# A change to a kernel

A Trainium2 kernel in raw Bass. Each change is traced through the code before it is run; then its result is given, and at the end why.

## The inputs

From the reference program:

~~~python
kernel_name = 'mk_gps_d1_gnn_r8_9a852e'
~~~

The reference program's inputs, by name, type and shape:

~~~text
x: float32 [6250, 512]
src: int32 [100000]
dst: int32 [100000]
L0_gnn_W_self: float32 [512, 512]
L0_gnn_W_neigh: float32 [512, 512]
L0_gnn_bias: float32 [512]
L0_gnn_gamma: float32 [512]
L0_gnn_beta: float32 [512]
L0_mix_norm_gamma: float32 [512]
L0_mix_w_qkv: float32 [1536, 512]
L0_mix_w_out: float32 [512, 512]
L0_mix_out_gamma: float32 [512]
L0_ffn_Wg: float32 [512, 8]
L0_ffn_bg: float32 [8]
L0_ffn_W1: float32 [8, 512, 256]
L0_ffn_b1: float32 [8, 256]
L0_ffn_W2: float32 [8, 256, 512]
L0_ffn_b2: float32 [8, 512]
~~~

## The kernel

This version passes the check below. Parts that the changes do not touch are left out, as marked.

~~~python
# ... lines 1 to 5 stand in the diff
F32, F16, I32 = mybir.dt.float32, mybir.dt.float16, mybir.dt.int32
ALU = mybir.AluOpType
ACT = mybir.ActivationFunctionType
AX = mybir.AxisListType
MAX_ALL = bass.bass_isa.ReduceOp.max
P = 128
N_NODES, DIM = 6250, 512
N_EDGES = 100000
HEADS, HEAD_DIM = 8, 64
PAIRS = HEADS // 2
EXPERTS, HIDDEN = 8, 256
EPS = 1e-5
TILES = -(-N_NODES // P)
# ... lines 19 to 21 left out
KC = DIM // P
GROUP = 2
GROUPS = -(-N_EDGES // (GROUP * P)) + 1
G_PART = 98
G_BLOCKS = GROUPS // G_PART
ENTRIES = 441
EDGE_COLS = GROUP * (GROUPS + 1)
PER_CHUNK = ENTRIES // CHUNKS
PER_STEP = 8
RING = 3
XS = 2048.0
BIG = 1e30
X1W = 528
# ... lines 35 to 42 stand in the diff
        ctx.callback(self.clear)
    def clear(self):
        if self.named:
            self.nc.clear_and_free_semaphores(self.named)
            self.nc.all_engine_barrier()
    def sb(self, name, shape, dtype=F32):
        return self.ctx.enter_context(self.nc.sbuf_tensor(f"{self.stage}_{name}", shape, dtype))
    def ps(self, name, shape, dtype=F32):
        return self.ctx.enter_context(self.nc.psum_tensor(f"{self.stage}_{name}", shape, dtype))
    def sem(self, name):
        self.named.append(self.nc.alloc_semaphore(name=f"{self.stage}_{name}"))
        return self.named[-1]
    def sems(self, name, n):
        return [self.sem(f"{name}{i}") for i in range(n)]
def flat(ap):
    return ap.rearrange("p a b -> p (a b)")
def bcast(ap, n):
    return ap.unsqueeze(2).to_broadcast([ap.shape[0], ap.shape[1], n])
def wait_past(eng, sem, count):
    if not (isinstance(count, int) and count <= 0):
        eng.wait_ge(sem, count)
# ... lines 64 to 67 left out
def in_turn(eng, total, unroll, lag, body):
    for t in range(unroll):
        body(t, t)
    with eng.Fori(1, total // unroll) as c:
        for i in range(unroll):
            body(unroll * c + i, i)
    for t in range(total, total + lag):
        body(t, t % unroll)
def stage(total, t, lag):
    at = t - lag
    return at if not isinstance(t, int) or 0 <= at < total else None
def count_before(t, i):
    return t if i == 0 else t - 1
class Chain:
    def __init__(self, eng, sem, n, t):
        self.eng, self.sem, self.n, self.t, self.k = eng, sem, n, t, 0
    def __call__(self, ins):
        self.k += 1
        assert self.k <= self.n
        ins.then_inc(self.sem, 1)
        self.eng.wait_ge(self.sem, self.n * self.t + self.k)
def power_of_two(dve, link, out, biggest, one_over, tmp_i):
    link(dve.tensor_scalar(out, biggest, 1e-30, None, ALU.max))
# ... lines 91 to 96 stand in the diff
        x = m.sb("x", [P, CHUNK, DIM])
        xn = m.sb("xn", [P, CHUNK, DIM])
        halves = m.sb("halves", [P, CHUNK, 2, DIM], F16)
        stats = m.sb("stats", [P, CHUNK, 6])
        mv = m.sb("mv", [P, CHUNK, 2])
# ... lines 102 to 111 left out
        wmax = m.sb("wmax", [P, 1])
        wall = m.sb("wall", [P, 1])
        wscale = m.sb("wscale", [P, 1])
        wbits = m.sb("wbits", [P, 1], I32)
        unscale = m.sb("unscale", [P, 1])
# ... lines 117 to 129 stand in the diff
        oob = m.sb("oob", [P, (EXPERTS * BUCKET + P) // P], I32)
        psum_c = m.ps("psum_c", [P, 512])
        psum_e = [m.ps(f"psum_e{i}", [1, 512]) for i in range(3)]
        x_in, stored = m.sems("x_in", CHUNK), m.sems("stored", CHUNK)
        w_in, e_in, oob_st = m.sem("w_in"), m.sem("e_in"), m.sem("oob_st")
        x_free, stat_ok, mv_ok, veps_ok, sd_ok, inv_ok, scale_ok = (m.sem(s) for s in (
            "x_free", "stat_ok", "mv_ok", "veps_ok", "sd_ok", "inv_ok", "scale_ok"))
        hi_ok, lo_ok = m.sem("hi_ok"), m.sem("lo_ok")
        made, link_ok, wmax_ok, wall_ok = m.sem("made"), m.sem("link_ok"), m.sem("wmax_ok"), m.sem("wall_ok")
        split_ok, spare = m.sem("split_ok"), m.sem("spare")
        cnt_ok, prefix_ok, holds_ok, ent_ok = m.sem("cnt_ok"), m.sem("prefix_ok"), m.sem("holds_ok"), m.sem("ent_ok")
        var2_ok, sd2_ok = m.sem("var2_ok"), m.sem("sd2_ok")
        block = ctx.enter_context(nc.Block())
        @block.sync
        def _(sp):
# ... lines 145 to 168 left out
        def _(pool):
# ... lines 170 to 185 left out
            pool.affine_select(out=K.pad_bias[:, :], in_=K.pad_bias[:, :], compare_op=ALU.is_gt, fill=-BIG,
                               base=N_NODES, pattern=[[-P, TILES]], channel_multiplier=-1).then_inc(made, 1)
# ... lines 188 to 201 left out
        def _(act):
            def tiles(c):
                act.wait_ge(veps_ok, c + 1)
                act.activation(sd[:, :], veps[:, :], ACT.Sqrt).then_inc(sd_ok, 1)
                act.wait_ge(scale_ok, c + 1)
                for i in range(CHUNK):
                    wait_past(act, stored[i], 16 * c)
                    act.activation(xn[:, i, :], x[:, i, :], ACT.Identity, bias=shift[:, i:i + 1],
                                   scale=scale[:, i:i + 1]).then_inc(x_free, 1)
                    act.wait_ge(x_free, CHUNK * c + i + 1)
                    act.copy(halves[:, i, 0, :], xn[:, i, :]).then_inc(hi_ok, 1)
            chunks(act, tiles)
            act.wait_ge(var2_ok, 1)
            act.activation(sd_all[:, :], inv_all[:, :], ACT.Sqrt).then_inc(sd2_ok, 1)
        @block.tensor
        def _(pe):
            pe.wait_ge(made, 11)
            pe.wait_ge(cnt_ok, 1)
            pe.matmul(psum_c[0:G_PART, 0:G_BLOCKS], K.upper[0:G_PART, 0:G_PART], gcount[:, :], start=True, stop=True)
# ... lines 221 to 230 stand in the diff
            done = [0]
            def link(ins):
                done[0] += 1
                ins.then_inc(link_ok, 1)
                dve.wait_ge(link_ok, done[0])
            def edge_tables():
                dve.wait_ge(e_in, 48)
                dve.wait_ge(made, 11)
                link(dve.tensor_copy(K.dst[:, :], dst_i[:, :]))
                link(dve.memset(K.ent[:, :, :], 0))
# ... lines 241 to 273 stand in the diff
                    link(dve.tensor_scalar(wq[:, k, :], wq[:, k, :], gam[:, k:k + 1], None, ALU.mult))
                dve.tensor_reduce(wmax[:, :], flat(wq[:, :, :]), AX.X, ALU.max,
                                  apply_absolute_value=True).then_inc(wmax_ok, 1)
            def weights_split():
                dve.wait_ge(wall_ok, 1)
                power_of_two(dve, link, wscale[:, :], wall[:, :], unscale[:, :], wbits[:, :])
                link(dve.tensor_scalar(flat(K.wq_hi[:, :, :]), flat(wq[:, :, :]), wscale[:, :], None, ALU.mult))
                dve.scalar_tensor_tensor(out=flat(K.wq_lo[:, :, :]), in0=flat(wq[:, :, :]), scalar=wscale[:, :],
                                         in1=flat(K.wq_hi[:, :, :]), op0=ALU.mult, op1=ALU.subtract).then_inc(split_ok, 1)
            def tiles(c):
# ... lines 284 to 287 left out
                dve.sem_inc(spare, 1)
# ... lines 289 to 321 left out
def aggregate(nc, K, D):
    with ExitStack() as ctx:
        m = Memory(nc, ctx, "aggregate")
        rows = m.sb("rows", [P, RING, GROUP, 2 * DIM], F16)
        picks = m.sb("picks", [P, RING, GROUP, P], F16)
        cols = m.sb("cols", [P, RING, GROUP], I32)
# ... lines 328 to 335 left out
        rq, pad_bias = m.sb("rq", [P, CHUNK]), m.sb("pad_bias", [P, CHUNK])
# ... lines 337 to 341 left out
        ag = [m.ps(f"ag{i}", [P, DIM]) for i in range(2)]
        dg = m.ps("dg", [P, 512])
# ... lines 344 to 346 left out
        gathered, col_ok, picks_ok, ag_ok, acc_ok = (m.sem(s) for s in (
            "gathered_x", "col_ok", "picks_ok", "ag_ok", "acc_ok"))
        g_in = K.g_in
        spare = m.sem("spare")
        xr_in, tp_ok, xt_ok = m.sem("xr_in"), m.sem("tp_ok"), m.sem("xt_ok")
# ... lines 352 to 356 left out
        block = ctx.enter_context(nc.Block())
        @block.sync
        def _(sp):
            def chunk(c):
                for i in range(CHUNK):
                    t = CHUNK * c + i
                    wait_past(sp, tp_ok, t)
                    sp.dma_start(flat(xrow[:, :, :]), D["table"][bass.ds(t * P, P), :]).then_inc(xr_in, 16)
                    if i > 0:
                        sp.wait_ge(q_done, t)
                        sp.dma_start(D["q"][bass.ds((t - 1) * P, P), :], flat(q[:, :, :])).then_inc(q_st, 16)
                sp.wait_ge(q_done, CHUNK * c + CHUNK)
                sp.dma_start(D["q"][bass.ds((CHUNK * c + CHUNK - 1) * P, P), :], flat(q[:, :, :])).then_inc(q_st, 16)
            chunks(sp, chunk)
            sp.wait_ge(q_st, 16 * TILES)
        @block.gpsimd
        def _(pool):
            pool.memset(vbuf[:, :, :, P:P + 1], 1.0).then_inc(ones_ok, 1)
            def chunk(c):
                for e in range(PER_CHUNK):
                    n, slot = PER_CHUNK * c + e, e % RING
                    group = pool.value_load(K.ent[0:1, 0, bass.ds(n, 1)], min_val=0, max_val=EDGE_COLS - GROUP)
                    wait_past(pool, ag_ok, n - RING + 1)
                    pool.tensor_copy(cols[:, slot, :], K.src[:, bass.ds(group, GROUP)]).then_inc(col_ok, 1)
                    pool.wait_ge(col_ok, n + 1)
                    pool.sem_inc(spare, 1)
                    for u in range(GROUP):
                        pool.indirect_dma_start(rows[:, slot, u, :], None, D["table"],
                                                bass.IndirectOffsetOnAxis(ap=cols[:, slot, u:u + 1], axis=0)
                                                ).then_inc(g_in[slot], 16)
            chunks(pool, chunk)
        @block.tensor
        def _(pe):
            def entry(c, e):
                n, slot = PER_CHUNK * c + e, e % RING
                pe.wait_ge(g_in[slot], 16 * GROUP * (PER_CHUNK // RING * c + e // RING + 1))
                pe.wait_ge(picks_ok, n + 1)
                wait_past(pe, acc_ok, n if e == 0 else n - 1)
                for u in range(GROUP):
                    for h in range(2):
                        pe.matmul(ag[e % 2][:, :], picks[:, slot, u, :], rows[:, slot, u, h * DIM:(h + 1) * DIM],
                                  start=(u == 0 and h == 0), stop=(u == GROUP - 1 and h == 1))
                for u in range(GROUP):
                    mm = pe.matmul(dg[:, e % 2:e % 2 + 1], picks[:, slot, u, :], K.ones16[:, :],
                                   start=(u == 0), stop=(u == GROUP - 1))
                mm.then_inc(ag_ok, 1)
# ... lines 403 to 490 left out
        def _(dve):
            def pick(c, e):
                n, slot = PER_CHUNK * c + e, e % RING
                col = dve.value_load(K.ent[0:1, 0, bass.ds(n, 1)], min_val=0, max_val=EDGE_COLS - GROUP)
                win = dve.value_load(K.ent[0:1, 1, bass.ds(n, 1)], min_val=0, max_val=TILES - 1)
                wait_past(dve, ag_ok, n - RING + 1)
                for u in range(GROUP):
                    ins = dve.tensor_scalar(picks[:, slot, u, :], K.iota16[:, :], K.dst[:, bass.ds(col + u, 1)],
                                            K.base[:, bass.ds(win, 1)], ALU.subtract, ALU.is_equal)
                ins.then_inc(picks_ok, 1)
            def take(c, e):
                n = PER_CHUNK * c + e
                win = dve.value_load(K.ent[0:1, 1, bass.ds(n, 1)], min_val=0, max_val=TILES - 1)
                wait_past(dve, acc_ok, n)
                dve.wait_ge(ag_ok, n + 1)
                acc = flat(K.acc[:, bass.ds(win, 1), :])
                dve.tensor_tensor(acc, acc, ag[e % 2][:, :], ALU.add)
                deg = K.deg[:, bass.ds(win, 1)]
                dve.tensor_tensor(deg, deg, dg[:, e % 2:e % 2 + 1], ALU.add).then_inc(acc_ok, 1)
                pick(c, e + 1) if e < PER_CHUNK - 1 else pick(c + 1, 0)
            def chunk(c):
# ... lines 512 to 542 left out
                dve.tensor_copy(K.m_old[:, :], m_new[:, :]).then_inc(m_chain, 1)
                for p in range(PAIRS):
                    ins = dve.tensor_scalar(diag[:, p, :], K.ident[:, :], m_new[:, p:p + 1], None, ALU.mult)
                ins.then_inc(diag_ok, 1)
# ... lines 547 to 549 left out
                for i in range(CHUNK):
                    dve.tensor_tensor(kbuf[:, i, :], kbuf[:, i, :], bank_b[:, :], ALU.subtract).then_inc(k_less, 1)
                    if i < 4:
                        take(c, e1 + 3 + i)
                dve.wait_ge(decay_ok, c + 1)
                dve.wait_ge(ct_ok, c + 1)
                for p in range(PAIRS):
                    ins = dve.scalar_tensor_tensor(out=K.context[:, p, :], in0=K.context[:, p, :],
                                                   scalar=decay[:, p:p + 1], in1=ct[p // 2][:, p % 2, :],
                                                   op0=ALU.mult, op1=ALU.add)
# ... lines 560 to 565 stand in the diff
        w32 = m.sb("w32", [P, 2, KC, DIM])
        wo = m.sb("wo", [P, KC, DIM])
        wmax, wall, wscale = m.sb("wmax", [P, 1]), m.sb("wall", [P, 1]), m.sb("wscale", [P, 1])
        wbits = m.sb("wbits", [P, 1], I32)
        k_inv = m.sb("k_inv", [P, PAIRS])
# ... lines 571 to 574 left out
        w_in, o_in, v_in = m.sem("w_in"), m.sem("o_in"), m.sem("v_in")
        link_ok, wmax_ok, wall_ok = m.sem("link_ok"), m.sem("wmax_ok"), m.sem("wall_ok")
        heads_ok, tp_ok, heads_t_ok, c2_ok, c2_in = (m.sem(s) for s in ("heads_ok", "tp_ok", "heads_t_ok", "c2_ok", "c2_in"))
        block = ctx.enter_context(nc.Block())
        @block.sync
        def _(sp):
            sp.dma_start(w32[:, 0, :, :], D["w_self"]).then_inc(w_in, 16)
            sp.dma_start(w32[:, 1, :, :], D["w_neigh"]).then_inc(w_in, 16)
            sp.dma_start(wo[:, :, :], D["w_out"]).then_inc(o_in, 16)
            for i, name in enumerate(("bias", "gamma", "beta", "out_gamma")):
                sp.dma_start(K.vec[:, i, :], D[name].to_broadcast([P, DIM])).then_inc(v_in, 16)
            sp.dma_start(K.wg[:, :, :], D["w_gate"]).then_inc(v_in, 16)
            sp.dma_start(K.bg[:, :], D["b_gate"].to_broadcast([P, EXPERTS])).then_inc(v_in, 16)
            sp.wait_ge(v_in, 96)
        @block.gpsimd
        def _(pool):
            pool.wait_ge(wmax_ok, 1)
            pool.partition_all_reduce(wall[:, :], wmax[:, :], P, MAX_ALL).then_inc(wall_ok, 1)
        @block.tensor
        def _(pe):
            pe.wait_ge(heads_ok, 1)
            for p in range(PAIRS):
                mm = pe.transpose(tp[:, p, :], heads[:, p, :], K.ident[:, :])
            mm.then_inc(tp_ok, 1)
            pe.wait_ge(heads_t_ok, 1)
            pe.wait_ge(o_in, 16)
            for p in range(PAIRS):
                mm = pe.matmul(c2[p][:, :], heads_t[:, p, :], wo[:, p, :], start=True, stop=True)
            mm.then_inc(c2_ok, 1)
        @block.scalar
        def _(act):
            act.wait_ge(tp_ok, 1)
            act.copy(heads_t[:, :, :], tp[:, :, :]).then_inc(heads_t_ok, 1)
            act.wait_ge(c2_ok, 1)
            for p in range(PAIRS):
                act.copy(K.c2[:, p, :], c2[p][:, :]).then_inc(c2_in, 1)
        @block.vector
        def _(dve):
            done = [0]
            def link(ins):
                done[0] += 1
                ins.then_inc(link_ok, 1)
                dve.wait_ge(link_ok, done[0])
# ... lines 618 to 639 left out
def mix(nc, K, D):
    with ExitStack() as ctx:
# ... lines 642 to 653 left out
        logit, top, hot = m.sb("logit", [P, EXPERTS]), m.sb("top", [P, 1]), m.sb("hot", [P, EXPERTS])
        place, slot_f = m.sb("place", [P, EXPERTS]), m.sb("slot_f", [P, 1])
        slots, ids = m.sb("slots", [P, 1], I32), m.sb("ids", [P, 1], I32)
        tpx, tpm = m.ps("tpx", [P, 2 * KC, P], F16), m.ps("tpm", [P, 2 * KC, P], F16)
        tpq, tpy = m.ps("tpq", [P, KC, P]), m.ps("tpy", [P, KC, P])
# ... lines 659 to 668 stand in the diff
        def _(sp):
            def load(t):
                wait_past(sp, S.tpx_ok, t)
                sp.dma_start(flat(xrow[:, :, :]), D["table"][bass.ds(t * P, P), :]).then_inc(S.xr_in, 16)
                wait_past(sp, S.tpq_ok, t)
                sp.dma_start(flat(qrow[:, :, :]), D["q"][bass.ds(t * P, P), :]).then_inc(S.q_in, 16)
            def body(t, i):
                if (a := stage(TILES, t, 0)) is not None:
                    load(a)
                if (a := stage(TILES, t, LAG_GO)) is not None:
                    wait_past(sp, S.sum_ok, a)
                    sp.dma_start(xres[:, :], D["x"][bass.ds(a * P, P), :]).then_inc(S.xres_in, 16)
                if (a := stage(TILES, t, LAG_TAIL)) is not None:
                    sp.wait_ge(S.hot_ok, a + 1)
                    sp.dma_start(D["x1"][bass.ds(a * P, P), :], x1[:, (i - LAG_TAIL) % CHUNK, :]).then_inc(S.x1_st, 16)
            in_turn(sp, TILES, CHUNK, LAG_TAIL, body)
            sp.wait_ge(S.x1_st, 16 * TILES)
        @block.gpsimd
        def _(pool):
            def body(t, i):
# ... lines 689 to 704 left out
        def _(pe):
            def body(t, i):
                tile, go, tail = (stage(TILES, t, n) for n in (0, LAG_GO, LAG_TAIL))
                if tail is not None:
                    pe.wait_ge(S.y_ok, tail + 1)
                    wait_past(pe, S.y_t_ok, tail)
                    for k in range(KC):
                        mm = pe.transpose(tpy[:, k, :], y[:, (i - LAG_TAIL) % CHUNK, k, :], K.ident[:, :])
                    mm.then_inc(S.tpy_ok, 1)
                if tile is not None:
                    pe.wait_ge(S.xr_in, 16 * (tile + 1))
                    wait_past(pe, S.x_t_ok, tile)
                    for k in range(2 * KC):
                        mm = pe.transpose(tpx[:, k, :], xrow[:, k, :], K.ident16[:, :])
# ... lines 719 to 721 left out
                    for k in range(KC):
                        mm = pe.transpose(tpq[:, k, :], qrow[:, k, :], K.ident[:, :])
                    mm.then_inc(S.tpq_ok, 1)
                if tail is not None:
                    pe.wait_ge(S.y_t_ok, tail + 1)
                    wait_past(pe, S.slot_ok, tail)
                    for k in range(KC):
                        mm = pe.matmul(lg, y_t[:, k, :], K.wg[:, k, :], start=(k == 0), stop=(k == KC - 1))
                    mm.then_inc(S.lg_ok, 1)
                if go is not None:
# ... lines 732 to 737 left out
                    for j, (src, w, a, half, k) in enumerate(todo):
                        mm = pe.matmul(g[:, :], src[:, b, a + k, :], half[:, w, k, :], start=(j == 0),
# ... lines 740 to 790 left out
        def _(dve):
# ... lines 792 to 794 left out
            def body(t, i):
# ... lines 796 to 819 left out
                if go is not None:
# ... lines 821 to 846 left out
                    dve.tensor_scalar(x1[:, n, DIM:DIM + 1], mv1[:, 1:2], EPS, None, ALU.add).then_inc(S.var1_ok, 1)
                    dve.wait_ge(S.sd1_ok, go + 1)
                    link(dve.reciprocal(x1[:, n, DIM:DIM + 1], sd1[:, :]))
                    dve.scalar_tensor_tensor(out=x1[:, n, DIM + 1:DIM + 2], in0=mv1[:, 0:1], scalar=-1.0,
                                             in1=x1[:, n, DIM:DIM + 1], op0=ALU.mult, op1=ALU.mult).then_inc(S.norm1_ok, 1)
                if tail is not None:
                    link = Chain(dve, S.chain_d, 4, tail)
                    dve.wait_ge(S.rank_ok, tail + 1)
                    wait_past(dve, S.ids_st, 16 * tail)
# ... lines 856 to 858 left out
                    dve.tensor_copy(slots[:, :], slot_f[:, :])
                    dve.tensor_scalar(ids[:, :], K.node[:, :], 0.0, None, ALU.add)
                    link(dve.tensor_scalar(K.node[:, :], K.node[:, :], float(P), None, ALU.add))
                    dve.tensor_tensor(K.run[:, :], K.run[:, :], total, ALU.add).then_inc(S.slot_ok, 1)
                    dve.wait_ge(S.slot_ok, tail + 1)
# ... lines 864 to 870 stand in the diff
        b1, b2 = m.sb("b1", [P, 2, EXPERTS]), m.sb("b2", [P, EXPERTS, DIM])
        e_row, e_int = m.sb("e_row", [1, 6, EXPERTS]), m.sb("e_int", [1, EXPERTS], I32)
        t_in, t_val = m.sb("t_in", [1, XT, EXPERTS]), m.sb("t_val", [1, 2, XT, EXPERTS])
        t_sum = m.sb("t_sum", [1, 3, XT])
        lots = m.sb("lots", [1, 2, XT], I32)
        idx = m.sb("idx", [P, U], I32)
        rows, out = m.sb("rows", [P, U, X1W]), m.sb("out", [P, U, DIM])
        y, y_t = m.sb("y", [P, 2, KC, P]), m.sb("y_t", [P, 2, KC, P])
        h, h_t, f = m.sb("h", [P, 2, HIDDEN]), m.sb("h_t", [P, 2, 2, P]), m.sb("f", [P, DIM])
        ex, score = m.sb("ex", [P, EXPERTS]), m.sb("score", [P, U])
        tpy = [m.ps(f"tpy{i}", [P, KC, P]) for i in range(2)]
# ... lines 882 to 890 stand in the diff
            return t // U + 1 if isinstance(t, int) else (t - i) // U + 1
        @block.sync
        def _(sp):
            sp.dma_start(w1[:, :, :, :], D["w1"]).then_inc(S.w_in, 16)
            sp.dma_start(w2[:, :, :, :], D["w2"]).then_inc(S.w_in, 16)
            sp.dma_start(b1[:, :, :], D["b1"]).then_inc(S.b_in, 16)
            sp.dma_start(flat(b2[:, :, :]), D["b2"].to_broadcast([P, EXPERTS * DIM])).then_inc(S.b_in, 16)
            sp.wait_ge(S.lots_ok, 1)
            def round_(c):
                for i in range(U):
                    t = U * c + i
                    at = sp.value_load(lots[0:1, 1, bass.ds(t, 1)], min_val=0, max_val=EXPERTS * BUCKET)
                    wait_past(sp, out_st[i], 16 * c)
                    sp.sem_inc(S.gone, 1)
                    sp.dma_start(idx[:, i:i + 1], D["perm"][bass.ds(at, P), :]).then_inc(idx_in[i], 16)
            round_(0)
            with sp.Fori(1, XT // U) as c:
                round_(c)
        @block.gpsimd
        def _(pool):
            pool.memset(rows[:, :, :], 0.0).then_inc(S.cleared, 1)
            pool.wait_ge(S.cleared, 1)
            def round_(c):
                for i in range(U):
                    pool.wait_ge(idx_in[i], 16 * (c + 1))
                    pool.sem_inc(S.spare, 1)
                    pool.indirect_dma_start(rows[:, i, :], None, D["x1"],
                                            bass.IndirectOffsetOnAxis(ap=idx[:, i:i + 1], axis=0),
                                            bounds_check=ROWS - 1, oob_is_err=False).then_inc(rows_in[i], 16)
# ... lines 920 to 923 left out
            def scatter(t, j):
                pool.wait_ge(S.out_ok, t + 1)
                pool.sem_inc(S.spare, 1)
                pool.indirect_dma_start(D["out"], bass.IndirectOffsetOnAxis(ap=idx[:, j:j + 1], axis=0), out[:, j, :],
                                        None, bounds_check=ROWS - 1, oob_is_err=False).then_inc(out_st[j], 16)
            round_(0)
            with pool.Fori(1, XT // U) as c:
                round_(c)
            for t in range(XT - 5, XT):
                scatter(t, t % U)
            for i in range(U):
                pool.wait_ge(out_st[i], 16 * (XT // U))
# ... lines 936 to 950 stand in the diff
                    for k in range(KC):
# ... lines 952 to 966 stand in the diff
                    for k in range(2):
                        mm = pe.matmul(fp[b][:, :], h_t[:, b, k, :], flat(w2[:, bass.ds(e, 1), k, :]), start=(k == 0),
                                       stop=(k == 1))
# ... lines 970 to 990 stand in the diff
                                   bias=rows[:, i, DIM + 1:DIM + 2], scale=rows[:, i, DIM:DIM + 1]).then_inc(S.y_ok, 1)
# ... lines 992 to 998 stand in the diff
            def link(ins):
                done[0] += 1
                ins.then_inc(S.link_ok, 1)
                dve.wait_ge(S.link_ok, done[0])
            count, tiles, first, after, value, e_num = (e_row[:, k, :] for k in range(6))
# ... lines 1004 to 1024 left out
            link(dve.tensor_reduce(t_sum[:, 1, :], t_val[:, 1, :, :], AX.X, ALU.add))
            link(dve.tensor_reduce(t_sum[:, 2, :], t_val[:, 0, :, :], AX.X, ALU.add))
            link(dve.tensor_tensor(t_sum[:, 0, :], t_sum[:, 0, :], K.pos[0:1, 0:XT], ALU.mult))
            link(dve.tensor_scalar(t_sum[:, 0, :], t_sum[:, 0, :], float(P), float(EXPERTS * BUCKET), ALU.mult, ALU.add))
            link(dve.tensor_tensor(lots[:, 1, :], t_sum[:, 0, :], t_sum[:, 1, :], ALU.add))
            dve.tensor_copy(lots[:, 0, :], t_sum[:, 2, :]).then_inc(S.lots_ok, 1)
# ... lines 1031 to 1041 stand in the diff
                    for k in range(2):
# ... lines 1043 to 1050 stand in the diff
                    dve.tensor_tensor(f[:, :], fp[b][:, :], flat(b2[:, bass.ds(e, 1), :]), ALU.add).then_inc(S.f_ok, 1)
                    dve.wait_ge(S.f_ok, a + 1)
                    if not (isinstance(a, int) and a < U):
# ... lines 1054 to 1082 stand in the diff
            K.c2, K.vec = m2.sb("c2", [P, PAIRS, DIM]), m2.sb("vec", [P, 4, DIM])
            K.wg, K.bg, K.falling = m2.sb("wg", [P, KC, EXPERTS]), m2.sb("bg", [P, EXPERTS]), m2.sb("falling", [P, EXPERTS])
            K.unscale = m2.sb("unscale", [P, 1])
            fold(nc, K, D)
            mix(nc, K, D)
        acc_held.close()
        experts(nc, K, D)
def lay_out(a):
    def rows(w):
# ... lines 1092 to 1095 left out
    src = np.zeros(edges, np.int32)
    src[:N_EDGES] = a["src"]
    dst = np.full(edges, -1, np.int32)
# ... lines 1099 to 1126 left out
    D = {k: nc.dram_tensor(f"in_{k}", v.shape, mybir.dt.from_np(v.dtype), kind="ExternalInput").ap()
         for k, v in arrays.items()}
    for k, s, d in (("table", (ROWS, 2 * DIM), F16), ("q", (ROWS, DIM), F32), ("perm", (EXPERTS * BUCKET + P, 1), I32),
                    ("x1", (ROWS, X1W), F32)):
        D[k] = nc.dram_tensor(f"dram_{k}", s, d, kind="Internal").ap()
# ... lines 1132 to 1135 left out
~~~

## The check

Each version is built for the chip and then run in the instruction-level simulator with its race detector on. The run must end, and the outputs must be finite and agree with the reference within bounds. A version can fail by a data race, a semaphore race, a deadlock, NaN or inf, wrong values, a read of memory that it has not written, or a refusal by the build. The simulator fills memory that was never written with NaN and refuses most reads of bytes that still belong to an earlier tile. The race detector takes semaphore waits and drains, with what follows from them, as order. Queue order serves between TensorE's matmuls and transposes, except in the row-tile case below; on another engine it does not order a compute instruction's write after an earlier compute instruction's read, whatever the distance. It also counts as data races, when nothing orders them, two engines on one PSUM bank and 32-partition quadrant, reads included; two matmuls from different row tiles of one tiling mode into one bank and quadrant; and two Pool instructions in which different Q7 cores both read or both write the same 16 partitions, the cores being counted from each operand's start partition. A wait on an engine's compute instruction covers its earlier compute instructions. Most reads of SBUF or PSUM bytes last written under another tensor's name are refused, padding included.

## Change 1, to the kernel above

~~~diff
--- before.py
+++ after.py
@@ -1,5 +1,4 @@
 from contextlib import ExitStack
-from types import SimpleNamespace
 import numpy as np
 import concourse.bass as bass
 import concourse.mybir as mybir
@@ -35,8 +34,11 @@
 BUCKET = ROWS
 XT = ROWS // P + EXPERTS - 1
 UNROLL = 8
+ROUNDS = 44
 assert CHUNKS * CHUNK == TILES and G_PART * G_BLOCKS == GROUPS and PER_CHUNK * CHUNKS == ENTRIES
 assert GROUPS + TILES - 1 <= ENTRIES
+class Names:
+    pass
 class Memory:
     def __init__(self, nc, ctx, stage):
         self.nc, self.ctx, self.stage, self.named = nc, ctx, stage, []
@@ -91,6 +93,24 @@
     link(dve.tensor_scalar(tmp_i, out.bitcast(I32), 0x7F800000, None, ALU.bitwise_and))
     link(dve.tensor_scalar(one_over, tmp_i.bitcast(F32), 2.0 ** -14, None, ALU.mult))
     link(dve.reciprocal(out, one_over))
+def entry_groups(dve, link, K, begun, holds):
+    for b in range(G_BLOCKS):
+        link(dve.tensor_scalar(begun[:, :], K.pos[0:G_PART, 0:ENTRIES], K.gstart[:, b:b + 1], None, ALU.is_ge))
+        ins = dve.scalar_tensor_tensor(out=holds[:, b, :], in0=K.pos[0:G_PART, 0:ENTRIES], scalar=K.gend[:, b:b + 1],
+                                       in1=begun[:, :], op0=ALU.is_lt, op1=ALU.mult)
+        if b < G_BLOCKS - 1:
+            link(ins)
+    return ins
+def entry_sums(pe, K, psum_e, holds):
+    for r in range(3):
+        for b in range(G_BLOCKS):
+            mm = pe.matmul(psum_e[r][:, 0:ENTRIES], K.lhs[:, r, b:b + 1], holds[:, b, :],
+                           start=(b == 0), stop=(b == G_BLOCKS - 1))
+    return mm
+def entry_values(dve, link, K, psum_e, wrow):
+    link(dve.tensor_scalar(K.ent[:, 0, 0:ENTRIES], psum_e[0][:, 0:ENTRIES], float(GROUPS), float(GROUP), ALU.add, ALU.mult))
+    link(dve.tensor_tensor(wrow[:, :], psum_e[2][:, 0:ENTRIES], K.pos[0:1, 0:ENTRIES], ALU.mult))
+    link(dve.tensor_tensor(K.ent[:, 1, 0:ENTRIES], psum_e[1][:, 0:ENTRIES], wrow[:, :], ALU.add))
 def normalize(nc, K, D):
     with ExitStack() as ctx:
         m = Memory(nc, ctx, "normalize")
@@ -117,13 +137,9 @@
         dst_i = m.sb("dst_i", [P, EDGE_COLS], I32)
         dst_g = m.sb("dst_g", [G_PART, G_BLOCKS, GROUP * P], I32)
         gwin = m.sb("gwin", [G_PART, 2, G_BLOCKS], I32)
-        gfirst = m.sb("gfirst", [G_PART, G_BLOCKS])
         gcount = m.sb("gcount", [G_PART, G_BLOCKS])
         glast = m.sb("glast", [G_PART, G_BLOCKS])
-        gstart = m.sb("gstart", [G_PART, G_BLOCKS])
-        gend = m.sb("gend", [G_PART, G_BLOCKS])
         before = m.sb("before", [G_PART, G_BLOCKS])
-        lhs = m.sb("lhs", [G_PART, 3, G_BLOCKS])
         begun = m.sb("begun", [G_PART, ENTRIES])
         holds = m.sb("holds", [G_PART, G_BLOCKS, ENTRIES])
         wrow = m.sb("wrow", [1, ENTRIES])
@@ -221,10 +237,7 @@
             pe.matmul(psum_c[0:G_PART, G_BLOCKS:2 * G_BLOCKS], K.ones[0:G_PART, 0:G_PART], gcount[:, :],
                       start=True, stop=True).then_inc(prefix_ok, 1)
             pe.wait_ge(holds_ok, 1)
-            for r in range(3):
-                for b in range(G_BLOCKS):
-                    mm = pe.matmul(psum_e[r][:, 0:ENTRIES], lhs[:, r, b:b + 1], holds[:, b, :],
-                                   start=(b == 0), stop=(b == G_BLOCKS - 1))
+            mm = entry_sums(pe, K, psum_e, holds)
             mm.then_inc(ent_ok, 1)
         @block.vector
         def _(dve):
@@ -241,33 +254,30 @@
                 link(dve.tensor_reduce(gwin[:, 0, :], dst_g[:, :, :], AX.X, ALU.min))
                 link(dve.tensor_reduce(gwin[:, 1, :], dst_g[:, :, :], AX.X, ALU.max))
                 link(dve.tensor_scalar(gwin[:, :, :], gwin[:, :, :], 7, None, ALU.arith_shift_right))
-                link(dve.tensor_copy(gfirst[:, :], gwin[:, 0, :]))
+                link(dve.tensor_copy(K.gfirst[:, :], gwin[:, 0, :]))
                 link(dve.tensor_copy(glast[:, :], gwin[:, 1, :]))
-                link(dve.tensor_tensor(gcount[:, :], glast[:, :], gfirst[:, :], ALU.subtract))
+                link(dve.tensor_tensor(gcount[:, :], glast[:, :], K.gfirst[:, :], ALU.subtract))
                 dve.tensor_scalar(gcount[:, :], gcount[:, :], 1.0, None, ALU.add).then_inc(cnt_ok, 1)
                 dve.wait_ge(prefix_ok, 1)
                 link(dve.memset(before[:, 0:1], 0.0))
                 for b in range(1, G_BLOCKS):
                     link(dve.tensor_tensor(before[:, b:b + 1], before[:, b - 1:b],
                                            psum_c[0:G_PART, G_BLOCKS + b - 1:G_BLOCKS + b], ALU.add))
-                link(dve.tensor_tensor(gstart[:, :], before[:, :], psum_c[0:G_PART, 0:G_BLOCKS], ALU.add))
-                link(dve.tensor_tensor(gend[:, :], gstart[:, :], gcount[:, :], ALU.add))
-                link(dve.tensor_copy(lhs[:, 0, :], K.part[0:G_PART, :]))
-                link(dve.tensor_tensor(lhs[:, 1, :], gfirst[:, :], gstart[:, :], ALU.subtract))
-                link(dve.memset(lhs[:, 2, :], 1.0))
-                for b in range(G_BLOCKS):
-                    link(dve.tensor_scalar(begun[:, :], K.pos[0:G_PART, 0:ENTRIES], gstart[:, b:b + 1], None, ALU.is_ge))
-                    ins = dve.scalar_tensor_tensor(out=holds[:, b, :], in0=K.pos[0:G_PART, 0:ENTRIES],
-                                                   scalar=gend[:, b:b + 1], in1=begun[:, :],
-                                                   op0=ALU.is_lt, op1=ALU.mult)
-                    if b < G_BLOCKS - 1:
-                        link(ins)
+                link(dve.tensor_tensor(K.gstart[:, :], before[:, :], psum_c[0:G_PART, 0:G_BLOCKS], ALU.add))
+                link(dve.tensor_tensor(K.gend[:, :], K.gstart[:, :], gcount[:, :], ALU.add))
+                link(dve.tensor_copy(K.lhs[:, 0, :], K.part[0:G_PART, :]))
+                link(dve.tensor_tensor(K.lhs[:, 1, :], K.gfirst[:, :], K.gstart[:, :], ALU.subtract))
+                link(dve.memset(K.lhs[:, 2, :], 1.0))
+                ins = entry_groups(dve, link, K, begun, holds)
                 ins.then_inc(holds_ok, 1)
                 dve.wait_ge(ent_ok, 1)
-                link(dve.tensor_scalar(K.ent[:, 0, 0:ENTRIES], psum_e[0][:, 0:ENTRIES], float(GROUPS), float(GROUP),
-                                       ALU.add, ALU.mult))
-                link(dve.tensor_tensor(wrow[:, :], psum_e[2][:, 0:ENTRIES], K.pos[0:1, 0:ENTRIES], ALU.mult))
-                link(dve.tensor_tensor(K.ent[:, 1, 0:ENTRIES], psum_e[1][:, 0:ENTRIES], wrow[:, :], ALU.add))
+                entry_values(dve, link, K, psum_e, wrow)
+                link(dve.tensor_tensor(before[:, 0:1], before[:, G_BLOCKS - 1:G_BLOCKS],
+                                       psum_c[0:G_PART, 2 * G_BLOCKS - 1:2 * G_BLOCKS], ALU.add))
+                link(dve.tensor_scalar(wrow[:, 0:ROUNDS], K.pos[0:1, 1:ROUNDS + 1], float(ENTRIES), before[0:1, 0:1],
+                                       ALU.mult, ALU.is_lt))
+                link(dve.tensor_reduce(glast[0:1, 0:1], wrow[:, 0:ROUNDS], AX.X, ALU.add))
+                link(dve.tensor_copy(K.rounds[:, :], glast[0:1, 0:1]))
             def weights_max():
                 dve.wait_ge(w_in, 32)
                 for k in range(KC):
@@ -560,6 +570,87 @@
                 ins.then_inc(ct_done, 1)
             pick(0, 0)
             chunks(dve, chunk)
+def next_round(nc, K, D):
+    with ExitStack() as ctx:
+        m = Memory(nc, ctx, "list")
+        begun, holds = m.sb("begun", [G_PART, ENTRIES]), m.sb("holds", [G_PART, G_BLOCKS, ENTRIES])
+        wrow = m.sb("wrow", [1, ENTRIES])
+        psum_e = [m.ps(f"psum_e{i}", [1, 512]) for i in range(3)]
+        link_ok, holds_ok, ent_ok = m.sem("link_ok"), m.sem("holds_ok"), m.sem("ent_ok")
+        block = ctx.enter_context(nc.Block())
+        @block.tensor
+        def _(pe):
+            pe.wait_ge(holds_ok, 1)
+            entry_sums(pe, K, psum_e, holds).then_inc(ent_ok, 1)
+        @block.vector
+        def _(dve):
+            done = [0]
+            def link(ins):
+                done[0] += 1
+                ins.then_inc(link_ok, 1)
+                dve.wait_ge(link_ok, done[0])
+            link(dve.tensor_scalar(K.gstart[:, :], K.gstart[:, :], -float(ENTRIES), None, ALU.add))
+            link(dve.tensor_scalar(K.gend[:, :], K.gend[:, :], -float(ENTRIES), None, ALU.add))
+            link(dve.tensor_tensor(K.lhs[:, 1, :], K.gfirst[:, :], K.gstart[:, :], ALU.subtract))
+            entry_groups(dve, link, K, begun, holds).then_inc(holds_ok, 1)
+            dve.wait_ge(ent_ok, 1)
+            entry_values(dve, link, K, psum_e, wrow)
+    with ExitStack() as ctx:
+        m = Memory(nc, ctx, "further")
+        rows, picks = m.sb("rows", [P, GROUP, 2 * DIM], F16), m.sb("picks", [P, GROUP, P], F16)
+        cols = m.sb("cols", [P, GROUP], I32)
+        ag, dg = m.ps("ag", [P, DIM]), m.ps("dg", [P, 512])
+        g_in, col_ok, picks_ok, ag_ok, acc_ok, spare = (m.sem(s) for s in (
+            "g_in", "col_ok", "picks_ok", "ag_ok", "acc_ok", "spare"))
+        block = ctx.enter_context(nc.Block())
+        @block.gpsimd
+        def _(pool):
+            def entry(n):
+                group = pool.value_load(K.ent[0:1, 0, bass.ds(n, 1)], min_val=0, max_val=EDGE_COLS - GROUP)
+                wait_past(pool, ag_ok, n)
+                pool.tensor_copy(cols[:, :], K.src[:, bass.ds(group, GROUP)]).then_inc(col_ok, 1)
+                pool.wait_ge(col_ok, n + 1)
+                pool.sem_inc(spare, 1)
+                for u in range(GROUP):
+                    pool.indirect_dma_start(rows[:, u, :], None, D["table"],
+                                            bass.IndirectOffsetOnAxis(ap=cols[:, u:u + 1], axis=0)).then_inc(g_in, 16)
+            entry(0)
+            with pool.Fori(1, ENTRIES) as n:
+                entry(n)
+        @block.tensor
+        def _(pe):
+            def entry(n):
+                pe.wait_ge(g_in, 16 * GROUP * (n + 1))
+                pe.wait_ge(picks_ok, n + 1)
+                wait_past(pe, acc_ok, n)
+                for u in range(GROUP):
+                    for h in range(2):
+                        pe.matmul(ag[:, :], picks[:, u, :], rows[:, u, h * DIM:(h + 1) * DIM],
+                                  start=(u == 0 and h == 0), stop=(u == GROUP - 1 and h == 1))
+                for u in range(GROUP):
+                    mm = pe.matmul(dg[:, 0:1], picks[:, u, :], K.ones16[:, :], start=(u == 0), stop=(u == GROUP - 1))
+                mm.then_inc(ag_ok, 1)
+            entry(0)
+            with pe.Fori(1, ENTRIES) as n:
+                entry(n)
+        @block.vector
+        def _(dve):
+            def entry(n):
+                col = dve.value_load(K.ent[0:1, 0, bass.ds(n, 1)], min_val=0, max_val=EDGE_COLS - GROUP)
+                win = dve.value_load(K.ent[0:1, 1, bass.ds(n, 1)], min_val=0, max_val=TILES - 1)
+                wait_past(dve, acc_ok, n)
+                for u in range(GROUP):
+                    ins = dve.tensor_scalar(picks[:, u, :], K.iota16[:, :], K.dst[:, bass.ds(col + u, 1)],
+                                            K.base[:, bass.ds(win, 1)], ALU.subtract, ALU.is_equal)
+                ins.then_inc(picks_ok, 1)
+                dve.wait_ge(ag_ok, n + 1)
+                acc = flat(K.acc[:, bass.ds(win, 1), :])
+                dve.tensor_tensor(acc, acc, ag[:, :], ALU.add)
+                deg = K.deg[:, bass.ds(win, 1)]
+                dve.tensor_tensor(deg, deg, dg[:, 0:1], ALU.add).then_inc(acc_ok, 1)
+            entry(0)
+            with dve.Fori(1, ENTRIES) as n:
+                entry(n)
 def fold(nc, K, D):
     with ExitStack() as ctx:
         m = Memory(nc, ctx, "fold")
@@ -659,10 +750,15 @@
         g, o = m.ps("g", [P, DIM]), m.ps("o", [P, DIM])
         small = m.ps("small", [P, 512])
         lg, rank, total = small[:, 0:8], small[:, 8:16], small[:, 16:24]
-        names = ("xr_in q_in xres_in tpx_ok tpq_ok tpm_ok x_t_ok q_t_ok m_t_ok mean_ok hi_ok lo_ok g_ok o_ok h_ok "
-                 "var_ok sd_ok norm_ok hn_ok hg_ok on_ok sum_ok x1_ok var1_ok sd1_ok norm1_ok y_ok tpy_ok y_t_ok lg_ok "
-                 "hot_ok rank_ok slot_ok chain_a chain_b chain_c chain_d x1_st spare ids_ok").split()
-        S = SimpleNamespace(ids_st=K.ids_st, **{s: m.sem(s) for s in names})
+        S = Names()
+        S.ids_st = K.ids_st
+        (S.xr_in, S.q_in, S.xres_in, S.tpx_ok, S.tpq_ok, S.tpm_ok, S.x_t_ok, S.q_t_ok, S.m_t_ok, S.mean_ok,
+         S.hi_ok, S.lo_ok, S.g_ok, S.o_ok, S.h_ok, S.var_ok, S.sd_ok, S.norm_ok, S.hn_ok, S.on_ok, S.sum_ok,
+         S.x1_ok, S.var1_ok, S.sd1_ok, S.norm1_ok, S.y_ok, S.tpy_ok, S.y_t_ok, S.lg_ok, S.hot_ok, S.rank_ok,
+         S.slot_ok, S.chain_a, S.chain_b, S.chain_c, S.chain_d, S.x1_st, S.spare, S.ids_ok) = (
+            m.sem(name) for name in ("xr_in q_in xres_in tpx_ok tpq_ok tpm_ok x_t_ok q_t_ok m_t_ok mean_ok hi_ok lo_ok g_ok o_ok h_ok "
+             "var_ok sd_ok norm_ok hn_ok on_ok sum_ok x1_ok var1_ok sd1_ok norm1_ok y_ok tpy_ok y_t_ok lg_ok "
+             "hot_ok rank_ok slot_ok chain_a chain_b chain_c chain_d x1_st spare ids_ok").split())
         LAG_GO, LAG_TAIL = 1, 3
         block = ctx.enter_context(nc.Block())
         @block.sync
@@ -864,7 +960,7 @@
             in_turn(dve, TILES, CHUNK, LAG_TAIL, body)
 def experts(nc, K, D):
     U = UNROLL
-    LAGS = SimpleNamespace(y=0, ty=1, h=2, th=3, f=4)
+    LAG_Y, LAG_TY, LAG_H, LAG_TH, LAG_F = range(5)
     with ExitStack() as ctx:
         m = Memory(nc, ctx, "experts")
         w1, w2 = m.sb("w1", [P, EXPERTS, KC, HIDDEN]), m.sb("w2", [P, EXPERTS, 2, DIM])
@@ -882,9 +978,11 @@
         hp = [m.ps(f"hp{i}", [P, HIDDEN]) for i in range(2)]
         tph = [m.ps(f"tph{i}", [P, 2, P]) for i in range(2)]
         fp = [m.ps(f"fp{i}", [P, DIM]) for i in range(2)]
-        names = ("w_in b_in link_ok lots_ok cleared y_ok sum_ok score_ok tpy_ok y_t_ok hp_ok h_ok tph_ok h_t_ok fp_ok "
-                 "f_ok out_ok spare gone").split()
-        S = SimpleNamespace(**{s: m.sem(s) for s in names})
+        S = Names()
+        (S.w_in, S.b_in, S.link_ok, S.lots_ok, S.cleared, S.y_ok, S.sum_ok, S.score_ok, S.tpy_ok, S.y_t_ok,
+         S.hp_ok, S.h_ok, S.tph_ok, S.h_t_ok, S.fp_ok, S.f_ok, S.out_ok, S.spare, S.gone) = (
+            m.sem(name) for name in ("w_in b_in link_ok lots_ok cleared y_ok sum_ok score_ok tpy_ok y_t_ok hp_ok h_ok tph_ok h_t_ok "
+             "fp_ok f_ok out_ok spare gone").split())
         idx_in, rows_in, out_st = m.sems("idx_in", U), K.rows_in, K.out_st
         block = ctx.enter_context(nc.Block())
         def turns(t, i):
@@ -936,15 +1034,15 @@
         @block.tensor
         def _(pe):
             def body(t, i):
-                if (a := stage(XT, t, LAGS.ty)) is not None:
-                    b = (i - LAGS.ty) % 2
+                if (a := stage(XT, t, LAG_TY)) is not None:
+                    b = (i - LAG_TY) % 2
                     pe.wait_ge(S.y_ok, a + 1)
                     wait_past(pe, S.y_t_ok, a - 1)
                     for k in range(KC):
                         mm = pe.transpose(tpy[b][:, k, :], y[:, b, k, :], K.ident[:, :])
                     mm.then_inc(S.tpy_ok, 1)
-                if (a := stage(XT, t, LAGS.h)) is not None:
-                    b = (i - LAGS.h) % 2
+                if (a := stage(XT, t, LAG_H)) is not None:
+                    b = (i - LAG_H) % 2
                     e = pe.value_load(lots[0:1, 0, bass.ds(a, 1)], min_val=0, max_val=EXPERTS - 1)
                     pe.wait_ge(S.y_t_ok, a + 1)
                     wait_past(pe, S.h_ok, a - 1)
@@ -952,15 +1050,15 @@
                         mm = pe.matmul(hp[b][:, :], y_t[:, b, k, :], flat(w1[:, bass.ds(e, 1), k, :]), start=(k == 0),
                                        stop=(k == KC - 1))
                     mm.then_inc(S.hp_ok, 1)
-                if (a := stage(XT, t, LAGS.th)) is not None:
-                    b = (i - LAGS.th) % 2
+                if (a := stage(XT, t, LAG_TH)) is not None:
+                    b = (i - LAG_TH) % 2
                     pe.wait_ge(S.h_ok, a + 1)
                     wait_past(pe, S.h_t_ok, a - 1)
                     for k in range(2):
                         mm = pe.transpose(tph[b][:, k, :], h[:, b, k * P:(k + 1) * P], K.ident[:, :])
                     mm.then_inc(S.tph_ok, 1)
-                if (a := stage(XT, t, LAGS.f)) is not None:
-                    b = (i - LAGS.f) % 2
+                if (a := stage(XT, t, LAG_F)) is not None:
+                    b = (i - LAG_F) % 2
                     e = pe.value_load(lots[0:1, 0, bass.ds(a, 1)], min_val=0, max_val=EXPERTS - 1)
                     pe.wait_ge(S.h_t_ok, a + 1)
                     wait_past(pe, S.f_ok, a - 1)
@@ -970,21 +1068,21 @@
                     mm.then_inc(S.fp_ok, 1)
             pe.wait_ge(S.w_in, 32)
             pe.wait_ge(S.lots_ok, 1)
-            in_turn(pe, XT, U, LAGS.f, body)
+            in_turn(pe, XT, U, LAG_F, body)
         @block.scalar
         def _(act):
             def body(t, i):
-                if (a := stage(XT, t, LAGS.ty)) is not None:
-                    b = (i - LAGS.ty) % 2
+                if (a := stage(XT, t, LAG_TY)) is not None:
+                    b = (i - LAG_TY) % 2
                     act.wait_ge(S.tpy_ok, a + 1)
                     wait_past(act, S.hp_ok, a - 1)
                     act.copy(y_t[:, b, :, :], tpy[b][:, :, :]).then_inc(S.y_t_ok, 1)
-                if (a := stage(XT, t, LAGS.h)) is not None:
-                    b = (i - LAGS.h) % 2
+                if (a := stage(XT, t, LAG_H)) is not None:
+                    b = (i - LAG_H) % 2
                     act.wait_ge(S.hp_ok, a + 1)
                     wait_past(act, S.tph_ok, a - 1)
                     act.copy(h[:, b, :], hp[b][:, :]).then_inc(S.h_ok, 1)
-                if (a := stage(XT, t, LAGS.y)) is not None:
+                if (a := stage(XT, t, LAG_Y)) is not None:
                     act.wait_ge(rows_in[i], 16 * turns(a, i))
                     wait_past(act, S.tpy_ok, a - 1)
                     act.activation(y[:, i % 2, :, :].rearrange("p a b -> p (a b)"), rows[:, i, 0:DIM], ACT.Identity,
@@ -992,7 +1090,7 @@
                     wait_past(act, S.score_ok, a)
                     act.activation(ex[:, :], rows[:, i, DIM + 2:DIM + 2 + EXPERTS], ACT.Exp,
                                    accum_out=score[:, i:i + 1]).then_inc(S.sum_ok, 1)
-            in_turn(act, XT, U, LAGS.f, body)
+            in_turn(act, XT, U, LAG_F, body)
         @block.vector
         def _(dve):
             done = [0]
@@ -1031,11 +1129,11 @@
             dve.wait_ge(S.lots_ok, 1)
             dve.wait_ge(S.b_in, 32)
             def body(t, i):
-                if (a := stage(XT, t, LAGS.y)) is not None:
+                if (a := stage(XT, t, LAG_Y)) is not None:
                     dve.wait_ge(S.sum_ok, a + 1)
                     dve.reciprocal(score[:, i:i + 1], score[:, i:i + 1]).then_inc(S.score_ok, 1)
-                if (a := stage(XT, t, LAGS.th)) is not None:
-                    b = (i - LAGS.th) % 2
+                if (a := stage(XT, t, LAG_TH)) is not None:
+                    b = (i - LAG_TH) % 2
                     e = dve.value_load(lots[0:1, 0, bass.ds(a, 1)], min_val=0, max_val=EXPERTS - 1)
                     dve.wait_ge(S.tph_ok, a + 1)
                     wait_past(dve, S.fp_ok, a - 1)
@@ -1043,8 +1141,8 @@
                         ins = dve.tensor_scalar(h_t[:, b, k, :], tph[b][:, k, :], b1[:, k, bass.ds(e, 1)], 0.0,
                                                 ALU.add, ALU.max)
                     ins.then_inc(S.h_t_ok, 1)
-                if (a := stage(XT, t, LAGS.f)) is not None:
-                    b, j = (i - LAGS.f) % 2, (i - LAGS.f) % U
+                if (a := stage(XT, t, LAG_F)) is not None:
+                    b, j = (i - LAG_F) % 2, (i - LAG_F) % U
                     e = dve.value_load(lots[0:1, 0, bass.ds(a, 1)], min_val=0, max_val=EXPERTS - 1)
                     dve.wait_ge(S.fp_ok, a + 1)
                     wait_past(dve, S.out_ok, a)
@@ -1054,29 +1152,49 @@
                         dve.wait_ge(out_st[j], 16 * (turns(a, j) - 1))
                     dve.scalar_tensor_tensor(out=out[:, j, :], in0=f[:, :], scalar=score[:, j:j + 1],
                                              in1=rows[:, j, 0:DIM], op0=ALU.mult, op1=ALU.add).then_inc(S.out_ok, 1)
-            in_turn(dve, XT, U, LAGS.f, body)
+            in_turn(dve, XT, U, LAG_F, body)
 def program(nc, D):
     with ExitStack() as ctx:
         m = Memory(nc, ctx, "all")
-        K = SimpleNamespace(
-            g_in=m.sems("g_in", RING), ids_st=m.sem("ids_st"), rows_in=m.sems("rows_in", UNROLL),
-            out_st=m.sems("out_st", UNROLL),
-            ident=m.sb("ident", [P, P]), upper=m.sb("upper", [P, P]), ones=m.sb("ones", [P, P]),
-            ident16=m.sb("ident16", [P, P], F16), iota16=m.sb("iota16", [P, P], F16), ones16=m.sb("ones16", [P, 1], F16),
-            pos=m.sb("pos", [P, 512]), part=m.sb("part", [P, G_BLOCKS]), base=m.sb("base", [P, TILES]),
-            pad_bias=m.sb("pad_bias", [P, TILES]), rq=m.sb("rq", [P, TILES]), deg=m.sb("deg", [P, TILES]),
-            context=m.sb("context", [P, PAIRS, P + 1]), m_old=m.sb("m_old", [P, PAIRS]), run=m.sb("run", [P, EXPERTS]),
-            node=m.sb("node", [P, 1]), scratch=m.sb("scratch", [P, 64]))
+        K = Names()
+        K.g_in = m.sems("g_in", RING)
+        K.ids_st = m.sem("ids_st")
+        K.rows_in = m.sems("rows_in", UNROLL)
+        K.out_st = m.sems("out_st", UNROLL)
+        K.ident = m.sb("ident", [P, P])
+        K.upper = m.sb("upper", [P, P])
+        K.ones = m.sb("ones", [P, P])
+        K.ident16 = m.sb("ident16", [P, P], F16)
+        K.iota16 = m.sb("iota16", [P, P], F16)
+        K.ones16 = m.sb("ones16", [P, 1], F16)
+        K.pos = m.sb("pos", [P, 512])
+        K.part = m.sb("part", [P, G_BLOCKS])
+        K.base = m.sb("base", [P, TILES])
+        K.pad_bias = m.sb("pad_bias", [P, TILES])
+        K.rq = m.sb("rq", [P, TILES])
+        K.deg = m.sb("deg", [P, TILES])
+        K.context = m.sb("context", [P, PAIRS, P + 1])
+        K.m_old = m.sb("m_old", [P, PAIRS])
+        K.run = m.sb("run", [P, EXPERTS])
+        K.node = m.sb("node", [P, 1])
+        K.scratch = m.sb("scratch", [P, 64])
         acc_held = ctx.enter_context(ExitStack())
         K.acc = Memory(nc, acc_held, "held").sb("acc", [P, TILES, DIM])
         with ExitStack() as early:
             m2 = Memory(nc, early, "early")
             K.src, K.dst = m2.sb("src_cols", [P, EDGE_COLS], I32), m2.sb("dst_cols", [P, EDGE_COLS])
             K.ent = m2.sb("ent", [1, 2, ENTRIES + 7], I32)
+            K.rounds = m2.sb("rounds", [1, 1], I32)
+            K.gfirst, K.gstart, K.gend = (m2.sb(n, [G_PART, G_BLOCKS]) for n in ("gfirst", "gstart", "gend"))
+            K.lhs = m2.sb("lhs", [G_PART, 3, G_BLOCKS])
             K.kmax = m2.sb("kmax", [P, DIM])
             K.wq_hi, K.wq_lo = m2.sb("wq_hi", [P, KC, 3 * DIM], F16), m2.sb("wq_lo", [P, KC, 3 * DIM], F16)
             normalize(nc, K, D)
             aggregate(nc, K, D)
+            further = nc.values_load(K.rounds[0:1, 0:1], min_val=0, max_val=ROUNDS)
+            with nc.If(further > 0):
+                with nc.Fori(0, further):
+                    next_round(nc, K, D)
         with ExitStack() as late:
             m2 = Memory(nc, late, "late")
             K.wn_hi, K.wn_lo = m2.sb("wn_hi", [P, 2, KC, DIM], F16), m2.sb("wn_lo", [P, 2, KC, DIM], F16)
~~~

### Trace

1. Hunks in order.
- Import: `SimpleNamespace` goes.
- Constants: `ROUNDS = 44` and class `Names` arrive.
- Helpers `entry_groups`, `entry_sums`, `entry_values` take over code from `normalize`.
- `normalize`: `gfirst`, `gstart`, `gend`, `lhs` become `K.` tensors. Four DVE instructions are added that write `before`, `wrow`, `glast`, `K.rounds`.
- `next_round`: new stages "list" (3 PSUM tensors, 3 semaphores) and "further" (2 PSUM tensors, 6 semaphores).
- `mix` and `experts`: semaphore names are unpacked by tuple, and `hg_ok` is dropped. `LAGS.*` becomes `LAG_*`.
- `program`: `K` is built by assignments, five small early tensors are added, and `values_load`, `If` and `Fori` surround `next_round`.

2. Do the helpers issue the same instructions? `entry_groups` links `begun`, then links `holds[:, b, :]` for b = 0, 1, 2 and returns the b = 3 instruction. The caller adds `ins.then_inc(holds_ok, 1)`. `entry_sums` runs r = 0..2, b = 0..3 with start at b = 0 and stop at b = 3, and returns the twelfth matmul, which increments `ent_ok`. `entry_values` holds the same three linked instructions. The order is unchanged.

3. Who writes the moved tensors before the first read? `K.gfirst` is written by a linked `tensor_copy`, `K.gstart` and `K.gend` by linked adds. `K.lhs` rows 0, 1 and 2 come from a copy, a subtract and a memset, all linked. PE reads `K.lhs` only after `holds_ok`, and that increment follows all of them on DVE. Every element of each tensor is written, under its new name.

4. First added instruction: `before[:, 0:1] = before[:, 3:4] + psum_c[0:98, 7:8]`. The matmul on `K.ones` filled columns 4..7 with block totals, and `before[:, 3]` holds totals 0+1+2, so the sum is the count of all entries, on each of 98 partitions. Could the write overtake an older read of `before[:, 0:1]`? The readers were the b = 1 add and the `K.gstart` add, and each passed through `link`, which waits. Only one tensor input is in PSUM. PE's last `psum_c` write was covered by `prefix_ok`, its later writes go to the `psum_e` tensors, and it finished before `ent_ok`. There is no bank conflict.

5. Second: `wrow[:, 0:44] = (K.pos[0:1, 1:45] * 441.0) < before[0:1, 0:1]`. The pos slice has 44 elements inside 512. `wrow` was last read by the linked `K.ent[:, 1]` add, and `before` was just linked. One immediate and one `[1,1]` fp32 pointer scalar are legal: the Trainium skill's page on scalar operands says an immediate is fp32 whatever the other scalar's dtype. `K.pos` is filled in unprinted lines, but its printed use as entry number needs value j at column j.

6. Third and fourth: `tensor_reduce` into `glast[0:1, 0:1]`, then a copy to the I32 `K.rounds`. The older reader of `glast`, the `gcount` subtract, was linked. Input `[1,44]` and output `[1,1]` agree. Both instructions are linked, so the DVE waits for the read-after-write that the skill's VectorE page warns about.

7. What number comes out? GROUPS = ceil(100000/256)+1 = 392. The total is at most 392*49 = 19208, and 19208/441 = 43.6, giving at most 43 extra rounds, within `max_val=44`. The previous version passed with one list of 441 entries, so the checked input's total is at most 441, apart from entries that would add nothing. The assert gives 392+49-1 = 440 <= 441 for sorted destinations. With 440, already 441 < 440 is false, so rounds = 0.

8. Is the load of `K.rounds` ordered? The DVE waits on its link before ending `normalize`. `clear` then runs `all_engine_barrier`, and `aggregate` ends with another. Every engine's `values_load` comes after those. All engines read the same 0 and skip the `If` together, so no barrier inside is met by only some.

9. Is the skipped body still buildable and sound? In "list", `gstart` and `gend` drop by 441, `lhs[:, 1]` becomes gfirst minus the new gstart, and windows evaluate to gfirst + (pos - gstart). Entries past the end give (0+392)*2 = 784 = EDGE_COLS - GROUP, the bound itself. In "further", n = 0: DVE writes `picks` and increments `picks_ok` to 1; Pool writes `cols`, waits `col_ok` 1, and two gathers raise `g_in` to 32. PE waits 32 and 1, then `ag_ok` = 1, then DVE adds and sets `acc_ok` = 1. For n = 200 PE waits `g_in` 6432, `picks_ok` 201 and `acc_ok` 200. For n = 440 it waits 14112, 441 and 440. There is no cycle.

10. Could reuse race there? Pool rewrites `cols` after `ag_ok >= n`, which PE reached after both gathers landed. DVE rewrites `picks` after waiting `ag_ok` n in the previous trip. PE rewrites `ag` and `dg` after `acc_ok >= n`; the second DVE add's completion covers the first. Each of `ag` and `dg` is one bank. Both stages clear their semaphores behind their blocks, so a repeated round starts from zero.

11. Do the tuple lengths match? In `mix` the left side has 10+11+10+8 = 39 names, and the string has 15+6+8+10 = 39 in the same order. In `experts` both have 19, in the same order. `hg_ok` appears in no printed line; `mix` has omitted lines that could name it, and nothing printed settles that. The printed `LAGS` uses are all replaced: 0..4 from `range(5)` equal the old y, ty, h, th, f. No printed use of `SimpleNamespace` remains.

12. Space. Normalize trades its four small tensors for the same bytes in "early", plus 4 for `rounds` and its padding. During aggregate the early tensors add 4+48+48 = 100 bytes, plus padding. The totals cannot be formed, since many allocations are unprinted. "list" and "further" run after aggregate's buffers are released, and their own are far smaller: begun and holds 8820 bytes, rows and picks about 4.6 KB. PSUM uses 3 and then 2 banks.

13. Does `K` lose a member? Semaphores `g_in`, `ids_st`, `rows_in`, `out_st` and the seventeen tensors are each assigned, with the old shapes and order.

14. Weighing. No printed fault was met. The riskiest new access is the all-engine read of `K.rounds`, closed by `link(dve.tensor_copy(K.rounds[:, :], glast[0:1, 0:1]))` together with the barrier in `clear`. The remaining risk lies in an unprinted use of `hg_ok`, a tight space total, or the builder's handling of blocks inside `If` and `Fori`. The forecast is a pass, with the extra rounds skipped on this input.

Verdict before the run: it passes the check (chance of passing: 80 in 100).

### Result

The version failed with a data race.

~~~text
RaceCondition: Single-core race (core 0)
WRITE(late_wn_lo) without proper synchronization with prior op READ(early_rounds) which is Activation_sequencer instruction #592, but this WRITE is only synchronized with Activation_sequencer instructions through #590.
Prior Instruction I-15011 : ACT TensorLoad out=[R[Activation_tmp_load_early_rounds_15009]] in=[dt.int32@early_rounds_set:[[1, 1], [1, 1]]] 
Current Instruction I-15455 : DVE TensorScalarPtr wait:S[fold_link_ok]>=21 out=[dt.float16@late_wn_lo_set:[[4096, 128], [1, 4096]]] in=[dt.float32@fold_w32_set:[[4096, 128], [1, 4096]], dt.float32@fold_wscale_set:[[1, 128], [1, 1]], dt.float16@late_wn_hi_set:[[4096, 128], [1, 4096]]] op0=AluOpType.mult reverse0=False op1=AluOpType.subtract reverse1=False apply_transpose=False is_tensor_scalar_addr=False is_scalar_tensor_tensor=True is_tensor_tensor_scan=False negate_second_output=False  update:S[fold_link_ok]++1
~~~

## Trying a fix

The message names a write-after-read race. DVE I-15455 writes `late_wn_lo` in `fold` while the earlier ACT TensorLoad I-15011, sequencer instruction #592, reads `early_rounds`; the write is ordered only after ACT's #590. `nc.values_load(K.rounds[0:1, 0:1], ...)` is the added line that sets it off. It makes each engine read SBUF after the barrier that ends `aggregate`. With the `If` skipped, no barrier of `next_round` follows. Leaving `early` frees the bytes, `late` reuses them, and the fold's DVE waits say nothing of ACT's load. Step 8 ordered the load after its producer, not before its bytes' next writer. A repair that leaves `K.rounds` in `early` must order every engine's load before the `late` writes. A barrier directly after the load does so on both branches; moving `K.rounds` to `m` would cost lasting space.

~~~diff
--- before.py
+++ after.py
@@ -1193,4 +1193,5 @@
             aggregate(nc, K, D)
             further = nc.values_load(K.rounds[0:1, 0:1], min_val=0, max_val=ROUNDS)
+            nc.all_engine_barrier()
             with nc.If(further > 0):
                 with nc.Fori(0, further):
~~~

The barrier stands outside the `If`, so every engine meets it once after its own load, and DVE's write of `wn_lo` follows all of those reads. The same kind of barrier already covers the `K.ent` loads of `aggregate`. It takes no SBUF or PSUM. The remaining risk is a second fault hidden by this one: an omitted use of `hg_ok` would have stopped the build earlier, so only later run-time faults are left. A pass is likely. Chance of passing: 88 in 100.

The patched version passed the check.

The pass confirms that an order after every engine's load and before the `late` writes was the missing part; it was not run on a chip, and whether the extra rounds work was not shown. Step 7 forecasts that they are skipped, and the message agrees, since the barriers inside a round would have ordered ACT's load before the DVE write. The patch cures the fault and keeps the change. It gives up the overlap of one engine's branch or `fold` work with another's load. A barrier after the `If` would also serve.

## Why change 1 failed

By the check's text and the message, a write over freed bytes needs order after every engine's read. Before, the closing barrier of `aggregate` covered all `early` reads.

On a chip the engines run independently, as the Trainium skill's architecture page says, and a late ACT load could read weight bits as the round count. DVE does many linked steps and waits for weights first, so whether the window is ever hit is not run.

The trace in hindsight. Step 8 settled the read after the write with "Every engine's `values_load` comes after those." What follows the read was never asked. Its own finding that all engines "skip the `If` together" meant that the barriers inside are skipped too. "All engines read the same 0" itself needed the missing order: without it a late load may meet bytes that `fold` has written.

Step 12 looked at space and placed `next_round`'s buffers after the release of `aggregate`'s, but did not take up the close of `early`, where `K.rounds` dies. The printed `program` showed that a read had been added between the barrier of `aggregate` and that close.

Step 14 named the right access as the riskiest, then closed it with a link and a barrier that both stand before it. Its "No printed fault was met" is false, since the missing order after the load is visible in the printed `program`; the patched version adds it there. The counts in steps 7, 9, 11, 12 and 13 hold on recount.

To carry over. When a change adds a read of a tensor, such as a register load, between a stage's last barrier and the close of the scope that owns the tensor, check what orders each engine's read before the next writes to those bytes, on every path, also the one where a conditional body with its barriers is skipped.
